# Ordering of the accumulating output adds in the tail: two add semaphores instead of three, a new tile order and wait table for the last routing group, and the place of its exponentials on the Activation engine

A Trainium2 kernel in raw Bass, reviewed for correctness before it was run.

## The reference

~~~python
import numpy as np
import jax
import jax.numpy as jnp
def _softmax(x, axis=-1):
    return jax.nn.softmax(x, axis=axis)
def _gelu(x):
    return jax.nn.gelu(x, approximate=True)
def _silu(x):
    return jax.nn.silu(x)
def _sigmoid(x):
    return jax.nn.sigmoid(x)
def _layernorm(x, axis=-1, eps=1e-05):
    m = jnp.mean(x, axis=axis, keepdims=True)
    v = jnp.var(x, axis=axis, keepdims=True)
    return (x - m) / jnp.sqrt(v + eps)
def _scatter_add(tgt, idx, src, axis=0):
    return tgt.at[idx].add(src)
def _segment_sum(src, seg, n):
    return jax.ops.segment_sum(src, seg, n)
kernel_name = 'mk_adaln_ffn_d1_seqx_r4_560e10'
def setup_inputs(seed: int=0):
    np.random.seed(seed)
    _w = jnp.asarray
    def _rec_inputs():
        import jax
        import jax.numpy as jnp
        _rk = jax.random.key(seed)
        x = 0.5 + 0.2887 * jax.random.normal(jax.random.fold_in(_rk, 1), (16, 256, 256), jnp.float32)
        _lenS = 256 - jax.random.randint(jax.random.fold_in(_rk, 7), (16,), 0, max(1, 256 // 4) + 1, jnp.int32)
        _lenS2 = 256 - jax.random.randint(jax.random.fold_in(_rk, 8), (16,), 0, max(1, 256 // 4) + 1, jnp.int32)
        condB_zX = jax.random.uniform(jax.random.fold_in(_rk, 11), (16,), jnp.float32, 0.0, 0.983423)
        condB_zY = jax.random.uniform(jax.random.fold_in(_rk, 12), (16,), jnp.float32, 0.0, 0.979075)
        condB_zR = jax.random.uniform(jax.random.fold_in(_rk, 13), (16,), jnp.float32, 0.0, 0.9968)
        return (x, condB_zX, condB_zY, condB_zR)
    x, condB_zX, condB_zY, condB_zR = _rec_inputs()
    def _L0_cond_setup():
        import jax, jax.numpy as jnp
        import numpy as np
        key = jax.random.key(seed)
        k1, k2, k3, k4 = jax.random.split(key, 4)
        B, H, W = (64, 256, 256)
        return {'y': jax.random.uniform(k1, (B, H, W), dtype=jnp.float32), 'zX': jax.random.uniform(k2, (B, 1), dtype=jnp.float32), 'zY': jax.random.uniform(k3, (B, 1), dtype=jnp.float32), 'zR': jax.random.uniform(k4, (B, 1), dtype=jnp.float32), 'dx': 1, 'dy': 1}
    _L0_cond_all = _L0_cond_setup()
    _L0_cond_in = {k: v for k, v in _L0_cond_all.items() if k in ()}
    del _L0_cond_all
    def _L0_ffn_setup():
        import jax, jax.numpy as jnp
        import numpy as np
        S, B, H = (512, 1, 256)
        N_HEADS = 16
        HEAD_DIM = H // N_HEADS
        E, K, F = (8, 2, 512)
        EPS = 1e-05
        def layernorm(x, w, b):
            mu = jnp.mean(x, axis=-1, keepdims=True)
            var = jnp.mean(jnp.square(x - mu), axis=-1, keepdims=True)
            return (x - mu) * jax.lax.rsqrt(var + EPS) * w + b
        key = jax.random.key(seed)
        ks = jax.random.split(key, 8)
        std = 0.02
        return {'x': jax.random.normal(ks[0], (S, B, H), dtype=jnp.float32), 'ln1_w': jnp.ones((H,), jnp.float32), 'ln1_b': jnp.zeros((H,), jnp.float32), 'in_proj_w': jax.random.normal(ks[1], (3 * H, H), jnp.float32) * std, 'in_proj_b': jnp.zeros((3 * H,), jnp.float32), 'out_proj_w': jax.random.normal(ks[2], (H, H), jnp.float32) * std, 'out_proj_b': jnp.zeros((H,), jnp.float32), 'ln2_w': jnp.ones((H,), jnp.float32), 'ln2_b': jnp.zeros((H,), jnp.float32), 'router_w': jax.random.normal(ks[3], (E, H), jnp.float32) * std, 'w1': jax.random.normal(ks[4], (E, H, F), jnp.float32) * std, 'w2': jax.random.normal(ks[5], (E, F, H), jnp.float32) * std}
    _L0_ffn_all = _L0_ffn_setup()
    _L0_ffn_in = {k: v for k, v in _L0_ffn_all.items() if k in ('ln1_w', 'ln1_b', 'in_proj_w', 'in_proj_b', 'out_proj_w', 'out_proj_b', 'ln2_w', 'ln2_b', 'router_w', 'w1', 'w2')}
    del _L0_ffn_all
    return {'x': x, 'condB_zX': condB_zX, 'condB_zY': condB_zY, 'condB_zR': condB_zR, 'L0_ffn_ln1_w': _L0_ffn_in['ln1_w'], 'L0_ffn_ln1_b': _L0_ffn_in['ln1_b'], 'L0_ffn_in_proj_w': _L0_ffn_in['in_proj_w'], 'L0_ffn_in_proj_b': _L0_ffn_in['in_proj_b'], 'L0_ffn_out_proj_w': _L0_ffn_in['out_proj_w'], 'L0_ffn_out_proj_b': _L0_ffn_in['out_proj_b'], 'L0_ffn_ln2_w': _L0_ffn_in['ln2_w'], 'L0_ffn_ln2_b': _L0_ffn_in['ln2_b'], 'L0_ffn_router_w': _L0_ffn_in['router_w'], 'L0_ffn_w1': _L0_ffn_in['w1'], 'L0_ffn_w2': _L0_ffn_in['w2']}
def reference(x, condB_zX, condB_zY, condB_zR, L0_ffn_ln1_w, L0_ffn_ln1_b, L0_ffn_in_proj_w, L0_ffn_in_proj_b, L0_ffn_out_proj_w, L0_ffn_out_proj_b, L0_ffn_ln2_w, L0_ffn_ln2_b, L0_ffn_router_w, L0_ffn_w1, L0_ffn_w2):
    import jax
    import jax.numpy as jnp
    def _L0_cond_ref(y, zX, zY, zR, dx, dy):
        import jax, jax.numpy as jnp
        import numpy as np
        yp_x = jnp.pad(y, ((0, 0), (0, 0), (1, 1)), mode='reflect')
        lap_x = (yp_x[:, :, :-2] - 2.0 * y + yp_x[:, :, 2:]) / (dx * dx)
        yp_y = jnp.pad(y, ((0, 0), (1, 1), (0, 0)), mode='reflect')
        lap_y = (yp_y[:, :-2, :] - 2.0 * y + yp_y[:, 2:, :]) / (dy * dy)
        du_dt = zX[:, :, None] * lap_x + zY[:, :, None] * lap_y + zR[:, :, None] * y * (1.0 - y)
        return du_dt
    def _L0_ffn_ref(x, ln1_w, ln1_b, in_proj_w, in_proj_b, out_proj_w, out_proj_b, ln2_w, ln2_b, router_w, w1, w2):
        import jax, jax.numpy as jnp
        import numpy as np
        S, B, H = (512, 1, 256)
        N_HEADS = 16
        HEAD_DIM = H // N_HEADS
        E, K, F = (8, 2, 512)
        EPS = 1e-05
        def layernorm(x, w, b):
            mu = jnp.mean(x, axis=-1, keepdims=True)
            var = jnp.mean(jnp.square(x - mu), axis=-1, keepdims=True)
            return (x - mu) * jax.lax.rsqrt(var + EPS) * w + b
        s, b, h = x.shape
        hn = layernorm(x, ln1_w, ln1_b)
        qkv = hn @ in_proj_w.T + in_proj_b
        q, k, v = jnp.split(qkv, 3, axis=-1)
        q = q.reshape(s, b, N_HEADS, HEAD_DIM)
        k = k.reshape(s, b, N_HEADS, HEAD_DIM)
        v = v.reshape(s, b, N_HEADS, HEAD_DIM)
        scores = jnp.einsum('sbnd,tbnd->bnst', q, k) / np.sqrt(HEAD_DIM)
        causal = jnp.tril(jnp.ones((s, s), bool))
        scores = jnp.where(causal[None, None], scores, -jnp.inf)
        probs = jax.nn.softmax(scores, axis=-1)
        attn = jnp.einsum('bnst,tbnd->sbnd', probs, v).reshape(s, b, h)
        attn = attn @ out_proj_w.T + out_proj_b
        x1 = x + attn
        hn2 = layernorm(x1, ln2_w, ln2_b).reshape(s * b, h)
        logits = hn2 @ router_w.T
        rp = jax.nn.softmax(logits, axis=-1)
        topw, topi = jax.lax.top_k(rp, K)
        gates = jnp.sum(jax.nn.one_hot(topi, E, dtype=hn2.dtype) * topw[..., None], axis=1)
        hmid = jax.nn.gelu(jnp.einsum('th,ehf->tef', hn2, w1), approximate=False)
        y = jnp.einsum('tef,efh->th', hmid * gates[:, :, None], w2)
        return x1 + y.reshape(s, b, h)
    x = x + _L0_ffn_ref(_L0_cond_ref(x, condB_zX[:, None], condB_zY[:, None], condB_zR[:, None], 1, 1), L0_ffn_ln1_w, L0_ffn_ln1_b, L0_ffn_in_proj_w, L0_ffn_in_proj_b, L0_ffn_out_proj_w, L0_ffn_out_proj_b, L0_ffn_ln2_w, L0_ffn_ln2_b, L0_ffn_router_w, L0_ffn_w1, L0_ffn_w2)
    return x
_drawn_inputs = setup_inputs
def setup_inputs(seed=0):
    import zlib
    import numpy as np
    out = dict(_drawn_inputs(seed))
    spreads = {'L0_ffn_ln1_w': (1.0, 0.6),
     'L0_ffn_ln1_b': (0.0, 0.559),
     'L0_ffn_in_proj_b': (0.0, 0.1),
     'L0_ffn_out_proj_b': (0.0, 0.1),
     'L0_ffn_ln2_w': (1.0, 0.6),
     'L0_ffn_ln2_b': (0.0, 0.8)}
    factors = {}
    for name, (base, spread) in spreads.items():
        noise = np.random.default_rng([zlib.crc32(name.encode()), seed]).standard_normal(out[name].shape)
        drawn = base * np.exp(spread * noise) if base else spread * noise
        out[name] = jnp.asarray(drawn.astype(out[name].dtype))
    for name, factor in factors.items():
        out[name] = (out[name] * factor).astype(out[name].dtype)
    return out
~~~

## The kernel before

This version passed the check below.

Parts that the change does not touch are left out, as marked.

~~~python
from contextlib import ExitStack
import concourse.bass as bass
from concourse import mybir
P = 128
F32 = mybir.dt.float32
F32R = mybir.dt.float32r
BF16 = mybir.dt.bfloat16
I32 = mybir.dt.int32
U32 = mybir.dt.uint32
ALU = mybir.AluOpType
ACT = mybir.ActivationFunctionType
AX = mybir.AxisListType.X
EPS = 1e-5
def adaln_moe_block(nc, x, zX, zY, zR, ln1_w, ln1_b, in_w, in_b, out_w, out_b, ln2_w, ln2_b,
                    router_w, w1, w2, out):
    S, B, H = x.shape
    NH, D = 16, H // 16
    E, _, F = w1.shape
    HC, FC = H // P, F // P
    G = B // P * S
    FEW = 4
    ORDER = [(c, p) for a, b in ((0, FEW), (FEW, S)) for c in range(B // P) for p in range(a, b)]
    AGAIN = S + FEW
    KV = S + 2 * FEW
    ENDS = (5, 9, 13, 18, 23, 27, G)
    GROUPS = [range(a, b) for a, b in zip((0,) + ENDS, ENDS)]
    NG = len(GROUPS)
    GMAX = max(len(r) for r in GROUPS)
    FIRST = [0] + [2 * e - (E - 1) for e in ENDS[:-1]] + [2 * G + E - 1]
    ALL = FIRST[NG]
    TMAX = max(b - a for a, b in zip(FIRST, FIRST[1:]))
    CAP = G * P + 2 * P
    ROW = H + 1 + E
    RING = 10
    NA = 3
    NX = 4
    NY = 5
    NM = 12
    SCALE = float(D) ** -0.5
    DU = 8
    AHEAD = 4
    TP = 4
    NPV = 3
    ctx = ExitStack()
    with ctx:
        def sb(name, shape, dt=F32):
            return ctx.enter_context(nc.sbuf_tensor(name, shape, dt))
        def psum(name):
            return ctx.enter_context(nc.psum_tensor(name, [P, 512], F32))
        def sem(name):
            return ctx.enter_context(nc.semaphore(name))
        def pair(name):
            return [sem(f"{name}{i}") for i in range(2)]
        xs_d = nc.dram_tensor("xs_d", [E * (CAP + P), ROW], F32).ap()
# ... lines 55 to 79 left out
        hT = sb("hT", [P, HC, P])
        aT = sb("aT", [P, HC, P])
        h2T = sb("h2T", [P, HC, P])
        q = sb("q", [P, 2, H])
        qk_prod = sb("qk_prod", [P, 2, TP * H])
        pv_prod = sb("pv_prod", [P, NPV, TP * H])
        sc = sb("sc", [P, 2, NH * S])
        pr = sb("pr", [P, NH * S])
        x1 = sb("x1", [P, 4, H])
        small = sb("small", [P, 64])
        rs = sb("rs", [P, 128])
        tt = sb("tt", [P, 2, TMAX, E])
        tf = sb("tf", [P, 3, TMAX])
        junk = sb("junk", [P, 2])
        mv = sb("mv", [P, 2, 2, 3])
        dev = sb("dev", [P, 2, 2])
        norm = sb("norm", [P, 2, 2, 2])
        power = sb("power", [P, 2])
        logits = sb("logits", [P, G, E])
        top8 = sb("top8", [P, G, 8])
        idx8 = sb("idx8", [P, G, 8], U32)
        idxf = sb("idxf", [P, 2, GMAX])
        smalli = sb("smalli", [P, 8], I32)
        chosen = sb("chosen", [P, GMAX * E], BF16)
        oh = sb("oh", [P, 2, GMAX * E])
        odd = sb("odd", [P, GMAX * E])
        sums = sb("sums", [P, (GMAX + 1) * E])
        slot_row = sb("slot_row", [P, 2, G], U32)
        pre_row = sb("pre_row", [P, E], U32)
        tab = sb("tab", [P, ALL], I32)
        iota_i = tab[:, 0:TMAX + 3 * E + 1]
        tabr = sb("tabr", [P, ALL], I32)
        behind_all = sb("behind_all", [P, NA - 1, NA * (ALL // NA + 2)], I32)
        behind = [behind_all[:, k, NA - 1 - k:NA - 1 - k + ALL] for k in range(NA - 1)]
        passed = sb("passed", [P, (NA - 1) * 44])
        apart = tt[:, 1, 0:(TMAX + E - 1) // E, :].rearrange("p a b -> p (a b)").bitcast(I32)
        live = sb("live", [P, TMAX])
        xin = sb("xin", [P, NX, H])
        tags = sb("tags", [P, NM, 1 + E])
        zrow = xp[:, :, :].rearrange("p i h -> p (i h)")[:, 0:ROW]
        y = sb("y", [P, NY, H])
        xT = sb("xT", [P, HC * P])
        hm_hmT = sb("hm_hmT", [P, 2 * F])
        hm, hmT = hm_hmT[:, 0:F], hm_hmT[:, F:2 * F]
        b_tr, b_qk, b_v, b_at, b_x, b_h, b_t, b_y = [psum(n) for n in
            ("b_tr", "b_qk", "b_v", "b_at", "b_x", "b_h", "b_t", "b_y")]
        names = """const_ready params_in ln_ready z_in win_in bias_in wT_ready wT_sb wr_sb bias_split bias_lo_in alpha_ready
            w1_in w2_in
            sums_ready scaled du_ready stats1 stats2 rstd xhat1 xhat2 hT_ready hT_sb h2T_ready h2T_sb
            qkv_ready qk_sb v_sb sc_ready exp_ready pv_piece pv_used aT_sb o_ready x1_ready lg_ready lg_sb
            rt_sub rt_exp rt_m rt_cum rt_cum_sb slots_ready tab_ready pre_ready
            x_tr xT_sb h_ready gelu_done hT2_ready hmT_sb w1_made y_ready y_sb pre_done
            dve_chain pool_chain""".split()
        s = {n: sem(n) for n in names}
        x_in = pair("x_in")
        y_added = [sem(f"y_added{i}") for i in range(NA)]
        x1_added = [sem(f"x1_added{i}") for i in range(4)]
        xin_in = [sem(f"xin_in{i}") for i in range(NX)]
        scattered = [sem(f"scattered{i}") for i in range(NG)]
        NCOPY = 4
        copied = [sem(f"copied{i}") for i in range(NCOPY)]
        wraw = kv[:, 0:8, :]
        wrraw = kv[0:E, 16, :]
        braw = kv[0:1, 17:21, :]
        blo = pv_prod[0:1, 0, :].bitcast(F32R)
        NPIECE = [p // TP + 1 for c, p in ORDER]
        PIECES = [sum(NPIECE[:g]) for g in range(G + 1)]
        NPLACES = 2 + S // TP
        ROUTE = {GROUPS[r][-1] + 3: r for r in range(NG - 1)}
        SPOTS = ((1, 1), (1, 1), (2, 0), (2, 1), (2, 1))
        SCATTER = {}
# ... lines 151 to 153 left out
        PREFIX = (G - AHEAD - 1, G - AHEAD, G - 2, G - 1)
        PLACES = {0: (), 1: (0,), 2: (0, 1), 3: (0, 1, 2), 4: (0, 0, 1, 2)}
        WANT = [0] * 10 + [2] * 10 + [1] * 2 + [2] * 11 + [1] * 2
# ... lines 157 to 164 left out
        SLOTS = {(g, n): [] for g in range(-AHEAD, G + 3) for n in range(NPLACES)}
        LEFT = []
        turned = raised = lowered = given = 0
        def next_slot(at):
            a = turned if turned < ALL and rows_by(turned) <= at else None
            b = raised if raised < turned else None
# ... lines 171 to 178 left out
        IN_LOOP = given
        TURNED = turned
# ... lines 181 to 184 left out
        TAIL = FIRST[NG - 1]
        def projected_late(g):
            return g > AGAIN
        LIGHT = 2 * FEW
        NORM_BY_ACT = 2 * FEW
        COUNT_FIRST = 10
        BY_DVE = FEW
        IDLE_UNTIL = min(g for g, n in SLOTS if any(b is not None for a, b, c, d in SLOTS[g, n]))
        BULK = {0: ("a0",), 1: ("a1",), 2: ("a2",), 3: ("a3",), 4: ("a4",), 5: ("a5",), 6: ("a6", "x1"), 7: ("a7", "b0"),
                8: ("b1", "b2"), 9: ("b3", "b4"), 10: ("b5", "b6"), 11: ("b7", "x2"), 13: ("x3",)}
        def runs(g0, n):
            out, g = [], g0
            while g < g0 + n:
                k = min(g0 + n - g, RING - g % RING)
                out.append((g, g % RING, k))
                g += k
            return out
        def given_in(g):
            return [d for n in range(NPLACES) for a, b, c, d in SLOTS.get((g, n), ()) if d is not None]
        def added_to(j):
            return y_added[j % NA], 16 * (j // NA + 1)
        w1_bufs = [qk_prod[:, 0, :], qk_prod[:, 1, :]] + [pv_prod[:, i, :] for i in range(NPV)]
        NW = len(w1_bufs)
        def w1_buf(j):
            return w1_bufs[(j - TURNED) % NW]
        def hidden(j):
            return ((b_h, hm), (b_t, hmT))[(j - TURNED) % 2]
        def half_of(g):
            return ORDER[g]
        def keys_at(g, t):
            c, _ = ORDER[g]
            return S + t if c and t < 2 * FEW else t
        def values_at(g, t):
            return KV + keys_at(g, t)
        block = ctx.enter_context(nc.Block())
        @block.sync
        def _(sp):
            def col(a):
                return a.rearrange("(k p) -> p k", p=P)
            for i, a in enumerate((zX, zY, zR)):
                sp.dma_start(z[:, i, :], a.rearrange("(o n) -> o n", o=1).to_broadcast([P, S])).then_inc(s["z_in"], 16)
            def load(g):
                c, p = half_of(g)
                i = g % 2
                if g >= 2:
                    sp.wait_ge(s["du_ready"], g - 1)
                sp.dma_start(xp[:, i, 1:H + 1], x[p, c * P:(c + 1) * P, :]).then_inc(x_in[i], 16)
                up, dn = xud[:, i, 0, :], xud[:, i, 1, :]
                first = up[0:1, :], x[p, 1:2, :]
                last = dn[P - 1:P, :], x[p, B - 2:B - 1, :]
                if c == 0:
                    sp.dma_start(first[0], first[1]).then_inc(x_in[i], 16)
                    sp.dma_start(up[1:P - 1, :], x[p, 0:P - 2, :]).then_inc(x_in[i], 16)
                    sp.dma_start(up[P - 1:P, :], x[p, P - 2:P - 1, :]).then_inc(x_in[i], 16)
                    sp.dma_start(dn, x[p, 1:P + 1, :]).then_inc(x_in[i], 16)
                else:
                    sp.dma_start(up, x[p, c * P - 1:(c + 1) * P - 1, :]).then_inc(x_in[i], 16)
                    sp.dma_start(dn[0:P - 2, :], x[p, c * P + 1:(c + 1) * P - 1, :]).then_inc(x_in[i], 16)
                    sp.dma_start(dn[P - 2:P - 1, :], x[p, (c + 1) * P - 1:(c + 1) * P, :]).then_inc(x_in[i], 16)
                    sp.dma_start(last[0], last[1]).then_inc(x_in[i], 16)
            def copy_x(i):
                n = S * B // NCOPY
# ... lines 247 to 270 left out
            def tile_in(j):
                if j in FIRST:
                    r = group_of(j)
                    sp.wait_ge(s["tab_ready"], r + 1)
                    sp.wait_ge(scattered[r], 32 * len(GROUPS[r]))
                if j == TAIL:
# ... lines 277 to 279 left out
                if j >= NM:
                    sp.wait_ge(*added_to(j - NM))
                row = sp.value_load(tabr[0:1, j:j + 1], min_val=0, max_val=E * CAP - P)
                sp.dma_start(xin[:, j % NX, :], xs_d[bass.ds(row, P), 0:H]).then_inc(xin_in[j % NX], 16)
                sp.dma_start(tags[:, j % NM, :], xs_d[bass.ds(row, P), H:ROW]).then_inc(xin_in[j % NX], 16)
            asked = [0]
            def ask(at, n):
                while asked[0] < min(n, ALL) and rows_by(asked[0]) <= at:
                    tile_in(asked[0])
# ... lines 289 to 293 left out
                    bulk(what[0], int(what[1]))
                for n in range(NPLACES):
                    for a, b, c, d in SLOTS[g, n]:
                        if a is not None:
                            ask((g, n), a + 2)
            for a, b, c, d in LEFT:
                if a is not None:
                    ask((G + 3, 0), a + 2)
            for i in range(NCOPY):
                sp.wait_ge(copied[i], 16)
            for i in range(4):
                sp.wait_ge(x1_added[i], 16 * (G // 4))
            for j in range(ALL - NA, ALL):
                sp.wait_ge(*added_to(j))
        @block.gpsimd
        def _(pool):
            links = [0]
            def link(ins):
                links[0] += 1
                ins.then_inc(s["pool_chain"], 1)
                pool.wait_ge(s["pool_chain"], links[0])
            link(pool.memset(power[:, :], -0.5))
            pool.memset(mv[:, :, :, :], -1.0).then_inc(s["const_ready"], 1)
            link(pool.memset(ident[:, :], 0.0))
            pool.affine_select(out=ident[:, :], in_=ident[:, :], compare_op=ALU.not_equal, fill=1.0, base=0,
                               pattern=[[-1, P]], channel_multiplier=1).then_inc(s["const_ready"], 1)
            pool.wait_ge(s["z_in"], 16 * 3)
            link(pool.tensor_tensor(alpha[:, 0, :], z[:, 0, :], z[:, 1, :], ALU.add))
            link(pool.tensor_scalar(alpha[:, 0, :], alpha[:, 0, :], -2.0, None, ALU.mult))
            link(pool.tensor_tensor(alpha[:, 0, :], alpha[:, 0, :], z[:, 2, :], ALU.add))
            pool.tensor_scalar(alpha[:, 1, :], z[:, 2, :], -1.0, None, ALU.mult).then_inc(s["alpha_ready"], 1)
            def later_constants():
                link(pool.memset(ones_b[:, :], 1.0))
                pool.affine_select(out=lower[:, :], in_=ones_b[:, :], compare_op=ALU.is_gt, fill=0.0, base=0,
                                   pattern=[[1, P]], channel_multiplier=-1).then_inc(s["const_ready"], 1)
                pool.memset(ones_r[:, :].bitcast(F32), 1.0).then_inc(s["const_ready"], 1)
                links_of = [pool.iota(iota_i[:, 0:TMAX], [[1, TMAX]], base=0, channel_multiplier=0),
                            pool.iota(iota_i[:, TMAX:TMAX + E], [[CAP, E]], base=P, channel_multiplier=0),
                            pool.iota(iota_i[:, TMAX + E:TMAX + 2 * E], [[CAP, E]], base=P - 1, channel_multiplier=-1),
                            pool.iota(iota_i[:, TMAX + 2 * E:TMAX + 3 * E], [[P, E]], base=E * CAP, channel_multiplier=1),
                            pool.iota(iota_i[:, TMAX + 3 * E:TMAX + 3 * E + 1], [[1, 1]], base=0, channel_multiplier=1),
                            *[pool.iota(idt[:, g:g + n], [[B, n]], base=p * B + c * P, channel_multiplier=1)
                              for g, c, p, n in ((0, 0, 0, FEW), (FEW, 1, 0, FEW), (2 * FEW, 0, FEW, S - FEW), (AGAIN, 1, FEW, S - FEW))]]
                links_of.append(pool.iota(behind_all[:, :, :].rearrange("p k (a b) -> p k a b", b=NA), [[0, NA - 1], [16, ALL // NA + 2], [0, NA]],
                                          base=0, channel_multiplier=0))
                link(links_of[-1])
                pool.tensor_copy(iota_f[:, :], iota_i[:, :]).then_inc(s["const_ready"], 1)
            def neighbours(g):
                i = g % 2
                pool.wait_ge(x_in[i], 80 * (g // 2 + 1))
                link(pool.tensor_copy(xp[:, i, 0:H + 2:H + 1], xp[:, i, 2:H:H - 3]))
                link(pool.tensor_tensor(xud[:, i, 0, :], xud[:, i, 0, :], xud[:, i, 1, :], ALU.add))
                pool.tensor_tensor(xud[:, i, 1, :], xp[:, i, 0:H], xp[:, i, 2:H + 2], ALU.add).then_inc(s["sums_ready"], 1)
            def diffuse(g):
                i = g % 2
                d = du[:, g % DU, :]
# ... lines 350 to 355 left out
            def deviations(g):
# ... lines 357 to 368 left out
                pool.tensor_tensor(norm[:, i, a:b, :], mv[:, i, a:b, 0:3:2],
                                   d.rearrange("p (k o) -> p k o", o=1).to_broadcast([P, b - a, 2]), ALU.mult).then_inc(s["rstd"], 1)
            def scatter(g):
                r = [r for r in range(NG) if g in GROUPS[r]][0]
# ... lines 373 to 385 left out
            def add_x1(g):
                c, p = half_of(g)
                pool.wait_ge(s["x1_ready"], g + 1)
                if c == 0 and p % (S // NCOPY) == 0:
                    pool.wait_ge(copied[p // (S // NCOPY)], 16)
                pool.dma_start(out[p, c * P:(c + 1) * P, :], x1[:, g % 4, :], accum_op=ALU.add).then_inc(x1_added[g % 4], 16)
            def add_y(j):
                pool.wait_ge(s["y_sb"], j + 1)
                if j in FIRST:
                    for i in range(4):
                        pool.wait_ge(x1_added[i], 16 * len([g for g in range(ENDS[group_of(j)]) if g % 4 == i]))
                if j > IN_LOOP:
                    for k in range(1, NA):
                        least = pool.value_load(behind[k - 1][0:1, j:j + 1], min_val=16, max_val=16 * ALL)
                        pool.wait_ge(y_added[(j - k) % NA], least)
                        at = (NA - 1) * (j - IN_LOOP) - k
                        pool.tensor_tensor(passed[:, at:at + 1], power[:, 0:1], power[:, 0:1], ALU.add)
                elif j >= 1:
                    pool.wait_ge(*added_to(j - 1))
                if j >= NA:
                    pool.wait_ge(*added_to(j - NA))
                pool.indirect_dma_start(out_rows, bass.IndirectOffsetOnAxis(ap=tags[:, j % NM, 0:1].bitcast(U32), axis=0),
                                        y[:, j % NY, :], None, compute_op=ALU.add).then_inc(y_added[j % NA], 16)
            def scatter_at(g, n):
                for step in SCATTER.get((g, n), ()):
                    scatter(step)
            later_constants()
            for g in range(-AHEAD + 1, BY_DVE - AHEAD):
                deviations(g)
            neighbours(BY_DVE)
            for g in range(BY_DVE - AHEAD - 1, G + 3):
                adds = given_in(g - 1)
                for j in adds[:1]:
                    add_y(j)
                if BY_DVE < g + AHEAD + 1 < G:
# ... lines 421 to 443 left out
        def _(act):
            def flat(t):
                return t[:, :, :].rearrange("p k b -> p (k b)")
            def scale(g):
                i, (_, p) = g % 2, half_of(g)
                if g >= DU:
                    act.wait_ge(s["x1_ready"], g - DU + 1)
                act.wait_ge(x_in[i], 80 * (g // 2 + 1))
                act.activation(du[:, g % DU, :], xp[:, i, 1:H + 1], ACT.Identity, bias=alpha[:, 0, p:p + 1],
                               scale=alpha[:, 1, p:p + 1]).then_inc(s["scaled"], 1)
# ... lines 454 to 456 left out
            def unit(src, g, k):
                at = g + 2 * k - 3 * (1 - k)
                if g == NORM_BY_ACT:
                    act.wait_ge(s[("xhat1", "xhat2")[k]], g)
                act.wait_ge(s["rstd"], at + 4)
                if k == 0:
                    act.wait_ge(s["hT_ready"], g - 1)
# ... lines 464 to 467 left out
                act.activation(dst, src, ACT.Identity, bias=norm[:, at % 2, k, 0:1],
                               scale=norm[:, at % 2, k, 1:2]).then_inc(s[("xhat1", "xhat2")[k]], 1)
            def affine(dst, bank, k):
                for c in range(HC):
# ... lines 472 to 497 left out
            def matrix(j):
# ... lines 499 to 501 left out
                if j in FIRST:
                    act.wait_ge(s["tab_ready"], group_of(j) + 1)
                e = act.value_load(tab[0:1, j:j + 1], min_val=0, max_val=E - 1)
                if j - TURNED >= NW:
# ... lines 506 to 510 left out
            def result(j):
                if j in FIRST:
                    act.wait_ge(s["tab_ready"], group_of(j) + 1)
                e = act.value_load(tab[0:1, j:j + 1], min_val=0, max_val=E - 1)
                act.wait_ge(s["y_ready"], j + 1)
                if j >= NY:
                    act.wait_ge(*added_to(j - NY))
                act.activation(y[:, j % NY, :], b_y[:, 0:H], ACT.Copy,
                               scale=tags[:, j % NM, bass.ds(e + 1, 1)]).then_inc(s["y_sb"], 1)
# ... lines 520 to 540 left out
            def values(g):
                act.activation(kv[:, values_at(g, half_of(g)[1]), :], b_v[:, 0:H], ACT.Copy).then_inc(s["v_sb"], 1)
            def odds(r):
                n = len(GROUPS[r])
                act.wait_ge(s["rt_sub"], r + 1)
# ... lines 546 to 589 left out
                if 0 <= g + 2 < G:
                    act.wait_ge(s["hT_ready"], g + 3)
                    if g == -2:
                        act.wait_ge(s["ln_ready"], 1)
                    if g + 2 >= 1:
                        act.wait_ge(s["qkv_ready"], g + 2)
                    affine(flat(hT), b_tr, 0).then_inc(s["hT_sb"], 1)
                place(g, 1)
                if (g < 0 or g >= LIGHT) and BY_DVE <= g + AHEAD + 1 < G:
                    scale(g + AHEAD + 1)
                for n in range(2, NPLACES):
                    place(g, n)
            slot(*LEFT[0])
            odds(NG - 1)
            for j in (TURNED, TURNED + 1):
                matrix(j)
            for a, b, c, d in LEFT[1:]:
                slot(a, b, c, d)
                if a is not None and a + 1 < ALL:
                    matrix(a + 1)
        @block.vector
        def _(dve):
            count = [0]
            def tick(ins):
                count[0] += 1
                ins.then_inc(s["dve_chain"], 1)
                return count[0]
            def need(n):
                dve.wait_ge(s["dve_chain"], n)
            def link(ins):
                need(tick(ins))
            def spread(col, n, m):
                return col.rearrange("p (n o) -> p n o", o=1).to_broadcast([P, n, m])
            def diffuse(g):
                i, (_, p) = g % 2, half_of(g)
                d = du[:, g % DU, :]
                if g == 0:
                    dve.wait_ge(s["alpha_ready"], 1)
                dve.wait_ge(x_in[i], 80 * (g // 2 + 1))
                edges = tick(dve.tensor_copy(xp[:, i, 0:H + 2:H + 1], xp[:, i, 2:H:H - 3]))
                by_x = tick(dve.tensor_scalar(d, xp[:, i, 1:H + 1], alpha[:, 1, p:p + 1], alpha[:, 0, p:p + 1], ALU.mult, ALU.add))
# ... lines 631 to 639 left out
                dve.scalar_tensor_tensor(out=d, in0=xud[:, i, 1, :], scalar=z[:, 0, p:p + 1], in1=d,
                                         op0=ALU.mult, op1=ALU.add).then_inc(s["du_ready"], 1)
            diffuse(0)
            def unit(src, g, k):
                at = g + 2 * k - 3 * (1 - k)
                dve.wait_ge(s["rstd"], at + 4)
                if k == 0 and g >= 2:
                    dve.wait_ge(s["hT_ready"], g - 1)
# ... lines 648 to 653 left out
            def result(j):
                if j in FIRST:
                    dve.wait_ge(s["tab_ready"], group_of(j) + 1)
                e = dve.value_load(tab[0:1, j:j + 1], min_val=0, max_val=E - 1)
                dve.wait_ge(s["y_ready"], j + 1)
                dve.wait_ge(*added_to(j - NY))
                dve.tensor_scalar(y[:, j % NY, :], b_y[:, 0:H], tags[:, j % NM, bass.ds(e + 1, 1)],
                                  live[:, j - TAIL:j - TAIL + 1], ALU.mult, ALU.mult).then_inc(s["y_sb"], 1)
            def top(g):
                dve.wait_ge(s["lg_sb"], g + 1)
# ... lines 664 to 669 left out
            def route_a(r, last):
# ... lines 671 to 680 left out
                dve.tensor_tensor(odd[:, 0:n * E].rearrange("p (g e) -> p g e", e=E), logits[:, g0:g0 + n, :],
                                  top8[:, g0:g0 + n, 0:1].to_broadcast([P, n, E]), ALU.subtract).then_inc(s["rt_sub"], 1)
            base, done, acc, top_of, s8, l8 = [rs[:, 16 * i:16 * i + E + 1] for i in range(6)]
            cnt, full, d8, col = [rs[:, 96 + 8 * i:104 + 8 * i] for i in range(4)]
# ... lines 685 to 693 left out
            def weigh(r):
                g0, n = GROUPS[r][0], len(GROUPS[r])
                A = odd[:, 0:n * E].rearrange("p (g e) -> p g e", e=E)
# ... lines 697 to 709 left out
            def route_slots(r):
# ... lines 711 to 713 left out
                tot = sums[:, n * E:(n + 1) * E]
                sv = tt[:, 0, 0:n, :]
                dve.wait_ge(s["rt_cum_sb"], r + 1)
                link(dve.tensor_tensor(sv, cum, base[:, 0:E].rearrange("p (o e) -> p o e", o=1).to_broadcast([P, n, E]), ALU.add))
                if r == 0:
                    pre = tick(dve.tensor_tensor(d8, cum[:, 0, :], kpre, ALU.add))
                for k in range(2):
                    last = tick(dve.tensor_tensor(ohv[:, k], ohv[:, k], sv, ALU.mult))
                need(last)
                link(dve.tensor_reduce(idxf[:, :, 0:n], ohv, AX, ALU.add))
                link(dve.tensor_tensor(base[:, 0:E], base[:, 0:E], tot, ALU.add))
                if r == 0:
                    need(pre)
                    link(dve.tensor_tensor(full, dump, d8, ALU.subtract))
                    link(dve.tensor_tensor(full, full, chosen[:, 0:E], ALU.mult))
                    dve.tensor_tensor(pre_row[:, :], full, d8, ALU.add).then_inc(s["pre_ready"], 1)
            def route_tiles(r):
                link(dve.tensor_tensor(cnt, base[:, 0:E], ebase, ALU.subtract))
                m, final = FIRST[r + 1] - FIRST[r], r == NG - 1
                link(dve.tensor_scalar(smalli[:, :], cnt, float(P - 1 if final else 0), None, ALU.add))
                link(dve.tensor_scalar(smalli[:, :], smalli[:, :], 7, None, ALU.arith_shift_right))
                link(dve.tensor_copy(full, smalli[:, :]))
                link(dve.tensor_tensor(full, full, done[:, 0:E], ALU.subtract))
                link(dve.tensor_tensor_scan(d8, top_of[:, 0:E], full, 0.0, ALU.mult, ALU.add))
                link(dve.tensor_scalar(acc[:, 1:E + 1], d8, float(m), None, ALU.min))
                link(dve.tensor_tensor(full, done[:, 0:E], acc[:, 0:E], ALU.subtract))
                dve.tensor_tensor(done[:, 0:E], full, acc[:, 1:E + 1], ALU.add)
                made = tick(dve.tensor_tensor(tt[:, 0, 0:m, 0:E - 1], spread(iota_t[:, 0:m], m, E - 1),
                                              acc[:, 1:E].rearrange("p (o e) -> p o e", o=1).to_broadcast([P, m, E - 1]), ALU.is_ge))
                last = tick(dve.scalar_tensor_tensor(out=s8[:, 0:E], in0=full, scalar=float(P), in1=ebase, op0=ALU.mult, op1=ALU.add))
                need(made)
                te = tick(dve.tensor_reduce(tf[:, 0, 0:m], tt[:, 0, 0:m, 0:E - 1], AX, ALU.add))
                need(last)
                link(dve.tensor_tensor(d8[:, 0:E - 1], s8[:, 1:E], s8[:, 0:E - 1], ALU.subtract))
                link(dve.tensor_tensor(tt[:, 1, 0:m, 0:E - 1], tt[:, 0, 0:m, 0:E - 1],
                                       d8[:, 0:E - 1].rearrange("p (o e) -> p o e", o=1).to_broadcast([P, m, E - 1]), ALU.mult))
                link(dve.tensor_reduce(tf[:, 1, 0:m], tt[:, 1, 0:m, 0:E - 1], AX, ALU.add))
                link(dve.scalar_tensor_tensor(out=tf[:, 1, 0:m], in0=iota_t[:, 0:m], scalar=float(P), in1=tf[:, 1, 0:m],
                                              op0=ALU.mult, op1=ALU.add))
                row = tabr[:, FIRST[r]:FIRST[r + 1]]
                if not final:
                    rows_made = tick(dve.tensor_scalar(row, tf[:, 1, 0:m], s8[:, 0:1], None, ALU.add))
                else:
                    link(dve.tensor_scalar(tf[:, 1, 0:m], tf[:, 1, 0:m], s8[:, 0:1], None, ALU.add))
                    link(dve.tensor_scalar(l8[:, 0:E], base[:, 0:E], float(P), None, ALU.subtract))
                    link(dve.tensor_tensor(d8[:, 0:E - 1], l8[:, 1:E], l8[:, 0:E - 1], ALU.subtract))
                    link(dve.tensor_tensor(tt[:, 1, 0:m, 0:E - 1], tt[:, 0, 0:m, 0:E - 1],
                                           d8[:, 0:E - 1].rearrange("p (o e) -> p o e", o=1).to_broadcast([P, m, E - 1]), ALU.mult))
                    link(dve.tensor_reduce(tf[:, 2, 0:m], tt[:, 1, 0:m, 0:E - 1], AX, ALU.add))
                    link(dve.tensor_scalar(tf[:, 2, 0:m], tf[:, 2, 0:m], l8[:, 0:1], None, ALU.add))
                    link(dve.tensor_tensor(tf[:, 2, 0:m], tf[:, 2, 0:m], tf[:, 1, 0:m], ALU.min))
                    rows_made = tick(dve.tensor_copy(row, tf[:, 2, 0:m]))
                    link(dve.tensor_tensor(tf[:, 1, 0:m], tf[:, 1, 0:m], tf[:, 2, 0:m], ALU.subtract))
                    dve.tensor_scalar(live[:, 0:m], tf[:, 1, 0:m], iota_p, None, ALU.is_le)
                need(te)
                if r == 0:
                    need(rows_made)
                    dve.tensor_copy(tab[:, 0:m], tf[:, 0, 0:m]).then_inc(s["tab_ready"], 1)
                else:
                    a, b = FIRST[r], FIRST[r + 1]
                    dve.tensor_copy(tab[:, a:b], tf[:, 0, 0:m])
                    need(rows_made)
                    step = tick(dve.tensor_tensor(apart[:, 0:m], tabr[:, a:b], tabr[:, a - 1:b - 1], ALU.subtract))
                    need(step)
                    step = tick(dve.tensor_scalar(apart[:, 0:m], apart[:, 0:m], P, -16, ALU.is_equal, ALU.mult))
                    need(step)
                    for k in range(NA - 1):
                        ins = dve.tensor_tensor(behind[k][:, a:b], apart[:, 0:m], behind[k][:, a:b], ALU.add)
                    ins.then_inc(s["tab_ready"], 1)
            for g in range(-AHEAD, G + 3):
                T = ORDER[g][1] + 1 if 0 <= g < G else 0
                def stats():
                    dve.wait_ge(s["du_ready"], g + 4)
                    if g + 3 >= 1:
                        dve.wait_ge(s["stats1"], g + 3)
                    return tick(dve.bn_stats(small[:, 48:54], du[:, (g + 3) % DU, :]))
                def aggregate(st):
                    need(st)
                    if g + 3 >= 2:
                        dve.wait_ge(s["rstd"], g + 2)
                    if g == -3:
# ... lines 795 to 829 left out
                if 0 <= g < G:
                    need(summed[-1])
                    link(dve.tensor_reduce(small[:, 0:NH], scv, AX, ALU.max))
                    dve.tensor_tensor(scv, scv, spread(small[:, 0:NH], NH, T), ALU.subtract).then_inc(s["sc_ready"], 1)
                if g - 1 in ROUTE:
                    weigh(ROUTE[g - 1])
# ... lines 836 to 854 left out
                if g == -3:
                    dve.wait_ge(s["bias_split"], 1)
                    dve.tensor_tensor(blo, braw.rearrange("o a h -> o (a h)"), bias[0:1, :].bitcast(F32),
                                      ALU.subtract).then_inc(s["bias_split"], 1)
                if g == -2:
                    dve.wait_ge(s["params_in"], 16 * 4)
                    dve.tensor_scalar(ln[:, 0:4:2, :], ln[:, 0:4:2, :], -1.0, None, ALU.mult).then_inc(s["ln_ready"], 1)
                v = g - 1
                T = ORDER[v][1] + 1 if 0 <= v < G else 0
                if 0 <= v < G:
# ... lines 865 to 884 left out
                    def value_products(m):
                        t0, t1 = m * TP, min(T, m * TP + TP)
                        at = PIECES[v] + m
                        if at >= NPV:
                            dve.wait_ge(s["pv_used"], at - NPV + 1)
                        dve.tensor_tensor(pv_prod[:, at % NPV, 0:(t1 - t0) * H].rearrange("p (t n d) -> p t n d", n=NH, d=D),
                                                kv[:, values_at(v, t0):values_at(v, t0) + t1 - t0, :].rearrange("p t (n d) -> p t n d", d=D),
                                                pr[:, 0:NH * T].rearrange("p (n t o) -> p t n o", t=T, o=1)[:, t0:t1, :, :].to_broadcast([P, t1 - t0, NH, D]),
                                          ALU.mult).then_inc(s["pv_piece"], 1)
                    for m in range(min(NPIECE[v], 2 if g == G else TP)):
                        value_products(m)
# ... lines 896 to 923 left out
        def _(pe):
# ... lines 925 to 981 left out
            def next_expert(j):
                if j in FIRST:
                    pe.wait_ge(s["tab_ready"], group_of(j) + 1)
                return expert(j)
            loaded = {}
# ... lines 987 to 1007 left out
            def router(g):
                pe.wait_ge(s["h2T_sb"], g + 1)
                pe.wait_ge(s["v_sb"], g + 4 if g + 3 in ROUTE else min(g + 5, G))
                if g >= 1:
                    pe.wait_ge(s["lg_sb"], g)
# ... lines 1013 to 1020 left out
            def count_tokens(r):
# ... lines 1022 to 1024 left out
                pe.wait_ge(s["lg_sb"], GROUPS[r][-1] + 1)
                pe.wait_ge(s["v_sb"], min(GROUPS[r][-1] + 5, G))
                pe.matmul(counts[:, 0:n * E], lower[:, :], chosen[:, 0:n * E], start=True, stop=False, skip_group_check=True)
                for i in range(1, n):
# ... lines 1029 to 1072 left out
            def turn_x1(g):
                pe.wait_ge(s["xhat2"], g + 1)
                pe.wait_ge(s["hT_sb"], min(g + 5, G))
                for k in range(HC):
                    mm = pe.transpose(b_tr[:, k * P:(k + 1) * P], ring[:, g % RING, k * P:(k + 1) * P], ident[:, :])
                mm.then_inc(s["h2T_ready"], 1)
            for g in range(-2, G + 3):
# ... lines 1080 to 1118 left out
                if 0 <= v < G:
                    T = half_of(v)[1] + 1
                    if v >= 1:
                        pe.wait_ge(s["x1_ready"], v)
                    for m in range(NPIECE[v]):
                        at = PIECES[v] + m
                        n = min(TP, T - m * TP)
                        if m >= 1:
                            keep_warm(g, 8)
                        pe.wait_ge(s["pv_piece"], at + 1)
                        for t in range(n):
                            for k in range(HC):
# ... lines 1131 to 1139 left out
_INS = ["x", "condB_zX", "condB_zY", "condB_zR", "L0_ffn_ln1_w", "L0_ffn_ln1_b", "L0_ffn_in_proj_w",
        "L0_ffn_in_proj_b", "L0_ffn_out_proj_w", "L0_ffn_out_proj_b", "L0_ffn_ln2_w", "L0_ffn_ln2_b",
        "L0_ffn_router_w", "L0_ffn_w1", "L0_ffn_w2"]
def kernel(**inputs):
# ... lines 1144 to 1148 left out
    for name in _INS:
        a = np.ascontiguousarray(inputs[name])
        arrays[f"in_{name}_dram"] = a
        args.append(nc.dram_tensor(f"in_{name}_dram", a.shape, mybir.dt.from_np(a.dtype), kind="ExternalInput").ap())
    out = nc.dram_tensor("out_dram", inputs["x"].shape, F32, kind="ExternalOutput").ap()
# ... lines 1154 to 1157 left out
~~~

## The change

The change lets the expert-result adds of the last routing group overlap more, with only two adds in flight. In that group each expert's partial tile is processed first, so with three or more tiles it no longer lies next to the full tile whose rows it overlaps. The Vector engine computes per tile whether the add may skip its wait on the previous add, and Pool loads that count from `tabw`. The last group's exponentials also run ahead of the first leftover slot, so that the final routing can finish earlier.

~~~diff
--- before.py
+++ after.py
@@ -31,9 +31,8 @@
     TMAX = max(b - a for a, b in zip(FIRST, FIRST[1:]))
     CAP = G * P + 2 * P
     ROW = H + 1 + E
     RING = 10
-    NA = 3
     NX = 4
     NY = 5
     NM = 12
     SCALE = float(D) ** -0.5
@@ -88,9 +87,9 @@
         x1 = sb("x1", [P, 4, H])
         small = sb("small", [P, 64])
         rs = sb("rs", [P, 128])
         tt = sb("tt", [P, 2, TMAX, E])
-        tf = sb("tf", [P, 3, TMAX])
+        tf = sb("tf", [P, 7, TMAX])
         junk = sb("junk", [P, 2])
         mv = sb("mv", [P, 2, 2, 3])
         dev = sb("dev", [P, 2, 2])
         norm = sb("norm", [P, 2, 2, 2])
@@ -108,11 +107,11 @@
         pre_row = sb("pre_row", [P, E], U32)
         tab = sb("tab", [P, ALL], I32)
         iota_i = tab[:, 0:TMAX + 3 * E + 1]
         tabr = sb("tabr", [P, ALL], I32)
-        behind_all = sb("behind_all", [P, NA - 1, NA * (ALL // NA + 2)], I32)
-        behind = [behind_all[:, k, NA - 1 - k:NA - 1 - k + ALL] for k in range(NA - 1)]
-        passed = sb("passed", [P, (NA - 1) * 44])
+        tabw_1 = sb("tabw_1", [P, 2 * (ALL // 2 + 1)], I32)
+        tabw = tabw_1[:, 1:ALL + 1]
+        passed = sb("passed", [P, 44])
         apart = tt[:, 1, 0:(TMAX + E - 1) // E, :].rearrange("p a b -> p (a b)").bitcast(I32)
         live = sb("live", [P, TMAX])
         xin = sb("xin", [P, NX, H])
         tags = sb("tags", [P, NM, 1 + E])
@@ -130,10 +129,9 @@
             rt_sub rt_exp rt_m rt_cum rt_cum_sb slots_ready tab_ready pre_ready
             x_tr xT_sb h_ready gelu_done hT2_ready hmT_sb w1_made y_ready y_sb pre_done
             dve_chain pool_chain""".split()
         s = {n: sem(n) for n in names}
-        x_in = pair("x_in")
-        y_added = [sem(f"y_added{i}") for i in range(NA)]
+        x_in, y_added = pair("x_in"), pair("y_added")
         x1_added = [sem(f"x1_added{i}") for i in range(4)]
         xin_in = [sem(f"xin_in{i}") for i in range(NX)]
         scattered = [sem(f"scattered{i}") for i in range(NG)]
         NCOPY = 4
@@ -201,9 +199,9 @@
             return out
         def given_in(g):
             return [d for n in range(NPLACES) for a, b, c, d in SLOTS.get((g, n), ()) if d is not None]
         def added_to(j):
-            return y_added[j % NA], 16 * (j // NA + 1)
+            return y_added[j % 2], 16 * (j // 2 + 1)
         w1_bufs = [qk_prod[:, 0, :], qk_prod[:, 1, :]] + [pv_prod[:, i, :] for i in range(NPV)]
         NW = len(w1_bufs)
         def w1_buf(j):
             return w1_bufs[(j - TURNED) % NW]
@@ -302,9 +300,9 @@
             for i in range(NCOPY):
                 sp.wait_ge(copied[i], 16)
             for i in range(4):
                 sp.wait_ge(x1_added[i], 16 * (G // 4))
-            for j in range(ALL - NA, ALL):
+            for j in (ALL - 2, ALL - 1):
                 sp.wait_ge(*added_to(j))
         @block.gpsimd
         def _(pool):
             links = [0]
@@ -333,9 +331,9 @@
                             pool.iota(iota_i[:, TMAX + 2 * E:TMAX + 3 * E], [[P, E]], base=E * CAP, channel_multiplier=1),
                             pool.iota(iota_i[:, TMAX + 3 * E:TMAX + 3 * E + 1], [[1, 1]], base=0, channel_multiplier=1),
                             *[pool.iota(idt[:, g:g + n], [[B, n]], base=p * B + c * P, channel_multiplier=1)
                               for g, c, p, n in ((0, 0, 0, FEW), (FEW, 1, 0, FEW), (2 * FEW, 0, FEW, S - FEW), (AGAIN, 1, FEW, S - FEW))]]
-                links_of.append(pool.iota(behind_all[:, :, :].rearrange("p k (a b) -> p k a b", b=NA), [[0, NA - 1], [16, ALL // NA + 2], [0, NA]],
+                links_of.append(pool.iota(tabw_1[:, :].rearrange("p (a b) -> p a b", b=2), [[16, ALL // 2 + 1], [0, 2]],
                                           base=0, channel_multiplier=0))
                 link(links_of[-1])
                 pool.tensor_copy(iota_f[:, :], iota_i[:, :]).then_inc(s["const_ready"], 1)
             def neighbours(g):
@@ -394,19 +392,17 @@
                 if j in FIRST:
                     for i in range(4):
                         pool.wait_ge(x1_added[i], 16 * len([g for g in range(ENDS[group_of(j)]) if g % 4 == i]))
                 if j > IN_LOOP:
-                    for k in range(1, NA):
-                        least = pool.value_load(behind[k - 1][0:1, j:j + 1], min_val=16, max_val=16 * ALL)
-                        pool.wait_ge(y_added[(j - k) % NA], least)
-                        at = (NA - 1) * (j - IN_LOOP) - k
-                        pool.tensor_tensor(passed[:, at:at + 1], power[:, 0:1], power[:, 0:1], ALU.add)
+                    behind = pool.value_load(tabw[0:1, j:j + 1], min_val=16, max_val=16 * ALL)
+                    pool.wait_ge(y_added[(j - 1) % 2], behind)
+                    pool.tensor_tensor(passed[:, j - IN_LOOP:j - IN_LOOP + 1], power[:, 0:1], power[:, 0:1], ALU.add)
                 elif j >= 1:
                     pool.wait_ge(*added_to(j - 1))
-                if j >= NA:
-                    pool.wait_ge(*added_to(j - NA))
+                if j >= 2:
+                    pool.wait_ge(*added_to(j - 2))
                 pool.indirect_dma_start(out_rows, bass.IndirectOffsetOnAxis(ap=tags[:, j % NM, 0:1].bitcast(U32), axis=0),
-                                        y[:, j % NY, :], None, compute_op=ALU.add).then_inc(y_added[j % NA], 16)
+                                        y[:, j % NY, :], None, compute_op=ALU.add).then_inc(y_added[j % 2], 16)
             def scatter_at(g, n):
                 for step in SCATTER.get((g, n), ()):
                     scatter(step)
             later_constants()
@@ -598,10 +594,10 @@
                 if (g < 0 or g >= LIGHT) and BY_DVE <= g + AHEAD + 1 < G:
                     scale(g + AHEAD + 1)
                 for n in range(2, NPLACES):
                     place(g, n)
+            odds(NG - 1)
             slot(*LEFT[0])
-            odds(NG - 1)
             for j in (TURNED, TURNED + 1):
                 matrix(j)
             for a, b, c, d in LEFT[1:]:
                 slot(a, b, c, d)
@@ -726,8 +722,32 @@
                     need(pre)
                     link(dve.tensor_tensor(full, dump, d8, ALU.subtract))
                     link(dve.tensor_tensor(full, full, chosen[:, 0:E], ALU.mult))
                     dve.tensor_tensor(pre_row[:, :], full, d8, ALU.add).then_inc(s["pre_ready"], 1)
+            def first_in_turn(m):
+                link(dve.tensor_tensor(full, acc[:, 1:E + 1], acc[:, 0:E], ALU.subtract))
+                link(dve.tensor_tensor(d8[:, 0:E - 1], full[:, 1:E], full[:, 0:E - 1], ALU.subtract))
+                link(dve.tensor_tensor(tt[:, 1, 0:m, 0:E - 1], tt[:, 0, 0:m, 0:E - 1],
+                                       d8[:, 0:E - 1].rearrange("p (o e) -> p o e", o=1).to_broadcast([P, m, E - 1]), ALU.mult))
+                link(dve.tensor_reduce(tf[:, 3, 0:m], tt[:, 1, 0:m, 0:E - 1], AX, ALU.add))
+                link(dve.tensor_scalar(tf[:, 3, 0:m], tf[:, 3, 0:m], full[:, 0:1], float(P), ALU.add, ALU.mult))
+                link(dve.memset(tf[:, 4, 0:1], 1.0))
+                link(dve.tensor_tensor(tf[:, 4, 1:m], tf[:, 0, 1:m], tf[:, 0, 0:m - 1], ALU.subtract))
+                link(dve.tensor_scalar(tf[:, 4, 0:m], tf[:, 4, 0:m], 1.0, None, ALU.min))
+                link(dve.tensor_tensor(tf[:, 3, 0:m], tf[:, 3, 0:m], tf[:, 4, 0:m], ALU.mult))
+                link(dve.tensor_scalar(tf[:, 5, 0:m], iota_t[:, 0:m], acc[:, E:E + 1], None, ALU.is_ge))
+                link(dve.tensor_scalar(tf[:, 6, 0:m], tf[:, 5, 0:m], float(P), -float(P), ALU.mult, ALU.add))
+                link(dve.tensor_tensor(tf[:, 1, 0:m], tf[:, 1, 0:m], tf[:, 3, 0:m], ALU.add))
+                link(dve.tensor_tensor(tf[:, 1, 0:m], tf[:, 1, 0:m], tf[:, 6, 0:m], ALU.add))
+            def alone(m):
+                link(dve.tensor_tensor(tf[:, 3, 1:m], tf[:, 2, 1:m], tf[:, 2, 0:m - 1], ALU.subtract))
+                link(dve.tensor_tensor(tf[:, 3, 1:m], tf[:, 3, 1:m], tf[:, 3, 1:m], ALU.mult))
+                link(dve.tensor_scalar(tf[:, 3, 1:m], tf[:, 3, 1:m], float(P * P), -16.0, ALU.is_ge, ALU.mult))
+                link(dve.tensor_scalar(tf[:, 4, 0:m], tf[:, 4, 0:m], -1.0, 1.0, ALU.mult, ALU.add))
+                link(dve.tensor_tensor(tf[:, 3, 1:m], tf[:, 3, 1:m], tf[:, 4, 1:m], ALU.mult))
+                link(dve.tensor_scalar(tf[:, 6, 0:m], tf[:, 5, 0:m], -16.0, None, ALU.mult))
+                link(dve.memset(tf[:, 4, 0:1], 0.0))
+                link(dve.tensor_tensor(tf[:, 4, 1:m], tf[:, 3, 1:m], tf[:, 6, 0:m - 1], ALU.min))
             def route_tiles(r):
                 link(dve.tensor_tensor(cnt, base[:, 0:E], ebase, ALU.subtract))
                 m, final = FIRST[r + 1] - FIRST[r], r == NG - 1
                 link(dve.tensor_scalar(smalli[:, :], cnt, float(P - 1 if final else 0), None, ALU.add))
@@ -760,27 +780,30 @@
                     link(dve.tensor_tensor(tt[:, 1, 0:m, 0:E - 1], tt[:, 0, 0:m, 0:E - 1],
                                            d8[:, 0:E - 1].rearrange("p (o e) -> p o e", o=1).to_broadcast([P, m, E - 1]), ALU.mult))
                     link(dve.tensor_reduce(tf[:, 2, 0:m], tt[:, 1, 0:m, 0:E - 1], AX, ALU.add))
                     link(dve.tensor_scalar(tf[:, 2, 0:m], tf[:, 2, 0:m], l8[:, 0:1], None, ALU.add))
+                    first_in_turn(m)
                     link(dve.tensor_tensor(tf[:, 2, 0:m], tf[:, 2, 0:m], tf[:, 1, 0:m], ALU.min))
                     rows_made = tick(dve.tensor_copy(row, tf[:, 2, 0:m]))
                     link(dve.tensor_tensor(tf[:, 1, 0:m], tf[:, 1, 0:m], tf[:, 2, 0:m], ALU.subtract))
                     dve.tensor_scalar(live[:, 0:m], tf[:, 1, 0:m], iota_p, None, ALU.is_le)
+                    alone(m)
                 need(te)
                 if r == 0:
                     need(rows_made)
                     dve.tensor_copy(tab[:, 0:m], tf[:, 0, 0:m]).then_inc(s["tab_ready"], 1)
                 else:
                     a, b = FIRST[r], FIRST[r + 1]
                     dve.tensor_copy(tab[:, a:b], tf[:, 0, 0:m])
                     need(rows_made)
-                    step = tick(dve.tensor_tensor(apart[:, 0:m], tabr[:, a:b], tabr[:, a - 1:b - 1], ALU.subtract))
+                    if final:
+                        step = tick(dve.tensor_copy(apart[:, 0:m], tf[:, 4, 0:m]))
+                    else:
+                        step = tick(dve.tensor_tensor(apart[:, 0:m], tabr[:, a:b], tabr[:, a - 1:b - 1], ALU.subtract))
+                        need(step)
+                        step = tick(dve.tensor_scalar(apart[:, 0:m], apart[:, 0:m], P, -16, ALU.is_equal, ALU.mult))
                     need(step)
-                    step = tick(dve.tensor_scalar(apart[:, 0:m], apart[:, 0:m], P, -16, ALU.is_equal, ALU.mult))
-                    need(step)
-                    for k in range(NA - 1):
-                        ins = dve.tensor_tensor(behind[k][:, a:b], apart[:, 0:m], behind[k][:, a:b], ALU.add)
-                    ins.then_inc(s["tab_ready"], 1)
+                    dve.tensor_tensor(tabw[:, a:b], apart[:, 0:m], tabw[:, a:b], ALU.add).then_inc(s["tab_ready"], 1)
             for g in range(-AHEAD, G + 3):
                 T = ORDER[g][1] + 1 if 0 <= g < G else 0
                 def stats():
                     dve.wait_ge(s["du_ready"], g + 4)
~~~

## The check

The check is the build for the chip, then a run in the instruction-level simulator with its race detector on. The run must end, and the outputs must be finite and agree with the reference within bounds. The ways it can end:

A. it passes
B. a data race: two accesses to the same memory (SBUF, PSUM or DRAM) that nothing orders, a PSUM bank conflict among them
C. a semaphore race: a wait that different increments can meet, or an increment or clear that is not ordered with a wait and can change what the wait sees
D. deadlock or hang: instructions wait on each other for ever, whether the build finds the cycle, the simulator stops, or the run times out
E. NaN or inf turns up in an output or on the way
F. wrong values: finite, but they differ from the reference by more than the check allows
G. a read of memory that was never written or still holds another tile's data, or an access out of bounds
H. the build refuses the kernel: no space, an operand or instruction that the hardware rules do not allow, or a check of the builder such as low-precision accumulation
I. the chip stops the program with an error

## The review, before the run

Sizes: G=32, FIRST=[0,3,11,19,29,39,47,71], ALL=71, TMAX=24. The last group covers tiles 47 to 70, so m=24.

**Semaphore arithmetic.** `tabw_1` holds 16*(i//2) over 72 entries, so `tabw[j]` is 16*((j+1)//2). That equals the count in `added_to(j-1)`. Subtracting 16 gives the count for j-3, which is already complete because j-1 waited for it. Each semaphore has one add in flight, since `pool.wait_ge(*added_to(j - 2))` is unconditional. SP's closing waits on tiles 69 and 70 cover both semaphores. The y ring (5) and the tags ring (12) still wait through `added_to`. Safe.

**Row order.** For an expert with n tiles, `first_in_turn` gives the first tile start+P(n-1) and tile i≥1 start+P(i-1). Among the real tiles the `min` with base-P moves only the partial tile, and `live` masks its repeated rows. With n=1 the row is as before. Padding tiles (j≥acc[E]) are not shifted, so their start exceeds base-P by at least 128 and `live` is zero. Values look right.

**Overlap among real tiles.** Within its turn the partial tile overlaps only the last tile, n-1 places later. For n≥3 the j-2 wait covers it. For n=2 the squared distance is below P² unless the tile is full, so it waits. The first tile of each expert waits on j-1 through `1-tf4`, and tile 47 has 0 in `tf4`. Safe.

**Padding tiles: least trusted.** `alone` ends with `tf[:, 4, 1:m] = min(tf[:, 3, 1:m], tf[:, 6, 0:m - 1])`, where `tf6` is -16 for every padding tile. A tile whose predecessor is padding therefore never waits for it. Such a tile is itself padding.

All padding tiles have expert 7 and row base-P, so they load the same tags and name the same rows of `out_rows`. The counts sum to 8192, or 64 full tiles. The eight roundings up typically add about 4, leaving about 3 of the 71 slots as padding. With padding at 68, 69 and 70, add 69 waits for 67 but not 68, and add 70 waits for 68 but not 69.

Each add is a read-modify-write of the same 128 rows with zeros, so the sum should survive. Nothing orders the two accesses, though: `y_sb` orders only the y data, and the Trainium skill's DMA page says DMAs on one queue are not ordered by it. The earlier version gave these tiles a row difference of 0, not P, so each one waited.

The earlier version already ran disjoint indirect adds and scatters concurrently and passed. The detector therefore probably resolves actual rows. What stays open is whether it skips indirect or accumulating DMAs.

**Vector chain.** The new steps are linked. `te`, needed by `tf0[1:m]-tf0[0:m-1]`, is covered by later links. `done` reads `full` before it is rewritten, with linked steps between. `apart` aliases `tt[:,1]` after its last linked reader. `live` reads `tf1`, which `alone` does not touch. `tf3[1:m]` and `tf6[0:m-1]` are written before they are read.

**Numerics.** Rows stay below 2^24. Squared distances are exact near 16384. `tf4` converts exactly to int32.

**Space and operands.** `tf` grows by 384 bytes per partition; the smaller wait table and `passed` give back more. `passed` has 44 columns, enough if IN_LOOP≥27; the schedule turns 40 tiles in the loop. Mixing a pointer scalar and an immediate in `tensor_scalar` is ordinary.

**`odds(NG - 1)` before `slot(*LEFT[0])`.** Activation now waits for `rt_sub` first. This hangs only if Vector's last `route_a`, or the count it leads to, needs work from LEFT[0]. The slots are pipelined on earlier slots' results, so a cycle looks unlikely, but those lines are not shown.

Chances: A 34%, B 47%, C 3%, D 8%, E 1%, F 4%, G 1%, H 1%, I 1%.

Forecast: B.

## The result

The version failed with a data race.

~~~text
RaceCondition: Single-core race (core 0)
READ(out_dram) without proper synchronization with prior op WRITE(out_dram) that updates y_added0 to 560, but this READ only waited on y_added0 >= 544. Both are SDMA packets (numbered per (queue, engine) ring, over the whole run, in the order their producers registered them): prior is packet #172 on SWDGE queue 0 (qPoolDynamic) engine 0; current is packet #173 on SWDGE queue 0 (qPoolDynamic) engine 0: same ring (engine 0), but no packet from #172 up to (not including) #173 carries DMB, and a bit on the later packet itself orders nothing before it. Remedy: DMB on the earlier packet (or one betw [cut]
Prior Instruction I-3500 :  PL DMACopy out=[dt.float32@out_dram_set:[[256, 4096], [1, 256]]] in=[dt.float32@y_set+768:[[1280, 128], [1, 256]], dt.uint32@tags_set+72:[[108, 128], [1, 1]], R[Pool_last_index_3498]] queue=qPoolDynamic mode=Copy oob_is_err=True cce_op=AluOpType.add single_packet=False ant_dge_precooked=False  update:S[y_added0]+=16
Current Instruction I-3516 :  PL DMACopy out=[dt.float32@out_dram_set:[[256, 4096], [1, 256]]] in=[dt.float32@y_set+1024:[[1280, 128], [1, 256]], dt.uint32@tags_set+81:[[108, 128], [1, 1]], R[Pool_last_index_3514]] queue=qPoolDynamic mode=Copy oob_is_err=True cce_op=AluOpType.add single_packet=False ant_dge_precooked=False  update:S[y_added1]+=16
~~~

## The repair

A later version passed the same check. Against the failing version:

~~~diff
--- before.py
+++ after.py
@@ -737,22 +737,20 @@
                 link(dve.tensor_scalar(tf[:, 5, 0:m], iota_t[:, 0:m], acc[:, E:E + 1], None, ALU.is_ge))
                 link(dve.tensor_scalar(tf[:, 6, 0:m], tf[:, 5, 0:m], float(P), -float(P), ALU.mult, ALU.add))
                 link(dve.tensor_tensor(tf[:, 1, 0:m], tf[:, 1, 0:m], tf[:, 3, 0:m], ALU.add))
                 link(dve.tensor_tensor(tf[:, 1, 0:m], tf[:, 1, 0:m], tf[:, 6, 0:m], ALU.add))
             def alone(m):
                 link(dve.tensor_tensor(tf[:, 3, 1:m], tf[:, 2, 1:m], tf[:, 2, 0:m - 1], ALU.subtract))
                 link(dve.tensor_tensor(tf[:, 3, 1:m], tf[:, 3, 1:m], tf[:, 3, 1:m], ALU.mult))
                 link(dve.tensor_scalar(tf[:, 3, 1:m], tf[:, 3, 1:m], float(P * P), -16.0, ALU.is_ge, ALU.mult))
                 link(dve.tensor_scalar(tf[:, 4, 0:m], tf[:, 4, 0:m], -1.0, 1.0, ALU.mult, ALU.add))
-                link(dve.tensor_tensor(tf[:, 3, 1:m], tf[:, 3, 1:m], tf[:, 4, 1:m], ALU.mult))
-                link(dve.tensor_scalar(tf[:, 6, 0:m], tf[:, 5, 0:m], -16.0, None, ALU.mult))
-                link(dve.memset(tf[:, 4, 0:1], 0.0))
-                link(dve.tensor_tensor(tf[:, 4, 1:m], tf[:, 3, 1:m], tf[:, 6, 0:m - 1], ALU.min))
+                link(dve.memset(tf[:, 3, 0:1], 0.0))
+                link(dve.tensor_tensor(tf[:, 4, 0:m], tf[:, 3, 0:m], tf[:, 4, 0:m], ALU.mult))
             def route_tiles(r):
                 link(dve.tensor_tensor(cnt, base[:, 0:E], ebase, ALU.subtract))
                 m, final = FIRST[r + 1] - FIRST[r], r == NG - 1
                 link(dve.tensor_scalar(smalli[:, :], cnt, float(P - 1 if final else 0), None, ALU.add))
                 link(dve.tensor_scalar(smalli[:, :], smalli[:, :], 7, None, ALU.arith_shift_right))
                 link(dve.tensor_copy(full, smalli[:, :]))
                 link(dve.tensor_tensor(full, full, done[:, 0:E], ALU.subtract))
                 link(dve.tensor_tensor_scan(d8, top_of[:, 0:E], full, 0.0, ALU.mult, ALU.add))
                 link(dve.tensor_scalar(acc[:, 1:E + 1], d8, float(m), None, ALU.min))
~~~

## Why

**Which adds the message names.** `y_added0` reaching 560 is 16*35. With `return y_added[j % 2], 16 * (j // 2 + 1)`, that makes the prior add even with j//2 = 34, so j = 68. The buffers agree: `tags_set+72` is slot 8 = 68 % 12, and `y_set+768` is slot 3 = 68 % 5. The current add uses tags slot 9, y slot 4 and `y_added1`, so it is j = 69.

**Where 544 comes from.** The iota gives `tabw[69]` = 16*(70//2) = 560, which is exactly the count for add 68. The Vector engine then adds `apart`, copied from `tf[:, 4, 0:m]`. A value of -16 turns 560 into 544, which add 66 already reaches. Pool executes `pool.wait_ge(y_added[(j - 1) % 2], behind)` with 544 and issues add 69 while add 68 may be in flight. The unconditional `added_to(j - 2)` covers add 67, not 68.

**Why the entry was -16.** In the last group, tile 69 has index 22. The faulty lines are:

`link(dve.tensor_scalar(tf[:, 6, 0:m], tf[:, 5, 0:m], -16.0, None, ALU.mult))`

`link(dve.tensor_tensor(tf[:, 4, 1:m], tf[:, 3, 1:m], tf[:, 6, 0:m - 1], ALU.min))`

`tf[:, 5]` is 1 from index `acc[E]` on, that is, for padding tiles. When tile 68 is padding, `tf[:, 6]` at index 21 is -16, and the `min` overrides whatever `tf[:, 3]` says.

Here `tf[:, 3]` says the right thing. Tiles 68 and 69 both get expert 7 and row base-P from the `min` against `tf[:, 2]`, so their distance is 0 and the term is 0, meaning wait. Both adds then read and write the same 128 rows of `out_dram`. The two packets reported sit on one ring with no barrier between them, as the message says.

The other term of the `min` cannot explain the report. It is -16 only for two tiles of one expert at least P rows apart. Those hold different tokens, so their adds do not meet.

**The repair.** It removes the `tf[:, 6]` line and the `min`. It clears index 0 of `tf[:, 3]` and writes the product `tf[:, 3, 0:m]` times `tf[:, 4, 0:m]`. In the last group a wait is now lowered only if the tile is not the first of its expert's turn and its row is at least P from its predecessor's. A padding tile behind a padding tile keeps its full count, 560 for tile 69.

This is a cure, because the missing order is restored. Wherever a wait is still skipped, the rows are disjoint.

The repair leaves the rest alone: two semaphores, the `tabw` table, the partial-tile-first order in `first_in_turn`, and the moved `odds(NG - 1)`. The later version passed with all of them, so none is the cause. The new `memset` only replaces the old one at index 0. `tf[:, 5]` and its use in `first_in_turn` remain.

**Not settled.** The value of `acc[E]` is not printed. The report requires it to be at most 21. If tile 67 were padding too, the pair 67 and 68 would have raced first, so 21 is likely, with tiles 68 to 70 as padding. Add 70 would by the same rule skip its wait on add 69; no report of that is shown. The message prints the whole `out_dram` pattern, so row-wise checking is an inference from the passing versions, which also skip waits between disjoint tiles.

## On a chip

The Trainium skill's DMA page says that an accumulating DMA reads its destination and writes it later, and that another write landing in between is lost, so the missing order is real on a chip. In this kernel the values would probably survive, by the code: `live` makes both adds zero, and add 69 has waited for 67 and everything before it, so no nonzero add to those rows is still in flight. No chip run is shown.

## The review in hindsight

The review named the cause and chose the right letter. The deciding step was to follow the `min` with `tf6` past the real tiles to the padding tiles: "A tile whose predecessor is padding therefore never waits for it." It then put numbers on the slots, 64 full tiles plus about 4 for rounding up, and wrote that "add 69 waits for 67 but not 68". That is the pair in the report. It also did not let the zero contribution excuse the overlap: the sum should survive, yet "Nothing orders the two accesses". What it left open, whether the detector skips indirect or accumulating DMAs, the run has answered: it checks them.

One gap, without effect here: the padding paragraph treats only padding behind padding. It does not say why the first padding tile is safe behind expert 7's last real tile. Their row distance is below P whenever rows overlap, so `tf3` keeps that wait.

## What to carry to other kernels

When a computed table decides which waits may be skipped, evaluate it for the filler entries too, and ask which rows a filler really addresses. An add of zeros still reads and writes its destination, so the race detector counts it like any other, and issuing both on one DMA queue does not order them. Be wary when a second condition is merged by `min` or "or" into a test that already proves disjointness, since it can override the one term that was right.
